# A change to a kernel

A Trainium2 kernel in raw Bass. Each change is traced through the code before it is run; then its result is given, and at the end why.

## The inputs

From the reference program:

~~~python
kernel_name = 'mk_hybrid_d1_jaxref_r8_8d0e67'
~~~

The reference program's inputs, by name, type and shape:

~~~text
L0_attn_a_x: float32 [1, 2048, 256]
L0_attn_a_Wq: float32 [256, 256]
L0_attn_a_Wk: float32 [64, 256]
L0_attn_a_Wv: float32 [64, 256]
L0_attn_a_Wo: float32 [256, 256]
L0_attn_a_bo: float32 [256]
L0_attn_a_q_norm_w: float32 [16]
L0_attn_a_k_norm_w: float32 [16]
L0_attn_b_Wa: float32 [256, 256]
L0_attn_b_Wx: float32 [256, 256]
L0_attn_b_ba: float32 [256]
L0_attn_b_bx: float32 [256]
L0_attn_b_Lam: float32 [256]
L0_ffn_gate_weight: float32 [64, 256]
L0_ffn_Wg: float32 [64, 176, 256]
L0_ffn_Wu: float32 [64, 176, 256]
L0_ffn_Wd: float32 [64, 256, 176]
L0_ffn_Sg: float32 [352, 256]
L0_ffn_Su: float32 [352, 256]
L0_ffn_Sd: float32 [256, 352]
~~~

## The kernel

This version passes the check below. Parts that the changes do not touch are left out, as marked.

~~~python
from contextlib import ExitStack
import numpy as np
import concourse.bass as bass
from concourse import mybir
F32 = mybir.dt.float32
BF16 = mybir.dt.bfloat16
U32 = mybir.dt.uint32
I32 = mybir.dt.int32
ALU = mybir.AluOpType
ACT = mybir.ActivationFunctionType
AX = mybir.AxisListType
P = 128
T, C = 2048, 256
NT = T // P
CT = 4
NC = NT // CT
CW = CT * P
CH = C // P
H, G, D = 16, 4, 16
# ... lines 20 to 22 left out
SOFT_CAP = 50.0
E, M, CAP, TOPK, NGRP, TOPG = 64, 176, 96, 6, 8, 3
MH = M // 2
MS = 352
SMS = [(0, 128), (128, 256), (256, MS)]
# ... lines 28 to 32 left out
EH = 4
NH = E // EH
RW = C + E + 4
VCOL = C + E
NACC = 4
YROWS = NACC * T + E
NXP = 2
K0 = NC - 1
# ... lines 41 to 45 left out
LN_EPS, RMS_EPS = 1e-5, 1e-6
def constants():
    p = np.arange(P)
    ident = np.eye(P)
    before = (p[:, None] < p[None, :]) * 1.0
# ... lines 51 to 73 left out
def hybrid_kernel(nc, x_d, wqkv_d, wo_d, bo_d, nw_d, gate_d, wgu_d, wd_d, sgu_d, sd_d, wab_d, bab_d,
                  const_d, cs_d, out_d, where):
    with ExitStack() as whole:
        def sem(name):
            return whole.enter_context(nc.semaphore(name))
        def keep(name, shape, dt=F32):
            return whole.enter_context(nc.sbuf_tensor(name, shape, dt))
        buf_d = [nc.dram_tensor(f"expert_in{f}", [E * CAP, RW], F32).ap() for f in range(2)]
        y_d = [nc.dram_tensor(f"expert_out{f}", [YROWS, C], F32).ap() for f in range(2)]
        buf_e = [b.rearrange("(e s) c -> s e c", s=CAP) for b in buf_d]
        xn_d = nc.dram_tensor("normed", [T, C], F32).ap()
# ... lines 85 to 95 stand in the diff
        sgu = keep("sgu", [P, CH, 2 * MS])
        sd = keep("sd", [P, SC, C])
        WovT = keep("WovT", [E, T])
        tri = keep("tri", [P, P], BF16)
        onesb = keep("onesb", [P, P], BF16)
        xp = [keep(f"xp{i}", [P, CT, RW]) for i in range(NXP)]
        didx = [keep(f"didx{i}", [P, CT, TOPK], U32) for i in range(NXP)]
# ... lines 103 to 125 left out
        def const(name):
            return consts[:, where[name][0]:where[name][1]]
        x_loaded = [sem(f"x_loaded{c}") for c in range(NC)]
        c_loaded, w_loaded, r_loaded, bo_loaded, wo_loaded, presets, zero_ready = map(
            sem, ("c_loaded", "w_loaded", "r_loaded", "bo_loaded", "wo_loaded", "presets", "zero_ready"))
        xna_ready, xnaT_psum, xnaT_ready, qkv_psum, qkv_copied, bias_added, sums_psum, vrep_ready = map(
            sem, ("xna_ready", "xnaT_psum", "xnaT_ready", "qkv_psum", "qkv_copied", "bias_added", "sums_psum", "vrep_ready"))
        early_exps, early_sel, early_tw, early_tanh = map(sem, ("early_exps", "early_sel", "early_tw", "early_tanh"))
        bab_loaded, wab_loaded = map(sem, ("bab_loaded", "wab_loaded"))
        tails_psum, tails_ready, parts_ready, spare_psum, spare_taken = map(
            sem, ("tails_psum", "tails_ready", "parts_ready", "spare_psum", "spare_taken"))
        scores_ready, tanh_done, exp_done, probs_used, av_copied = map(
            sem, ("scores_ready", "tanh_done", "exp_done", "probs_used", "av_copied"))
        cleared, weights2_loaded, out_stored = map(sem, ("cleared", "weights2_loaded", "out_stored"))
        rows_ready, rowsT_psum, rowsT_ready, logits_psum, shifted_ready, exps_ready = map(
            sem, ("rows_ready", "rowsT_psum", "rowsT_ready", "logits_psum", "shifted_ready", "exps_ready"))
        sel_ready, place_psum, placed, routed, tw_ready, tw_psum, last_taken, wov_copied = map(
            sem, ("sel_ready", "place_psum", "placed", "routed", "tw_ready", "tw_psum", "last_taken", "wov_copied"))
        shared_psum, shared_tanh, shared_act, shared_out, shared_added = map(
            sem, ("shared_psum", "shared_tanh", "shared_act", "shared_out", "shared_added"))
        dispatched = [sem(f"dispatched{i}") for i in range(NXP)]
        stored = [sem(f"stored{i}") for i in range(NXP)]
        last_index, last_rows, last_stored = map(sem, ("last_index", "last_rows", "last_stored"))
        w_ld = [sem(f"expert_weights{i}") for i in range(EU)]
        first_ld = [sem(f"first_weights{x}") for x in range(EX)]
        x_ld = [sem(f"expert_inputs{i}") for i in range(2)]
        xt_psum, xt_ready, gu_psum, gate_tanh, act_ready, down_psum, out_copied, meta_ready = map(
            sem, ("xt_psum", "xt_ready", "gu_psum", "gate_tanh", "act_ready", "down_psum", "out_copied", "meta_ready"))
        y_sent = [sem(f"y_sent{i}") for i in range(EU)]
# ... lines 155 to 186 stand in the diff
            dve.tensor_reduce(red[:], lg, AX.X, ALU.max)
            dve.drain()
            return dve.tensor_tensor(ex, lg, bcast(red[:], 2, [P, CT, E]), ALU.subtract)
        def best_experts(dve):
            dve.tensor_reduce(gs[:, :, 0:NGRP], ex.rearrange("p r (g e) -> p r g e", g=NGRP), AX.X, ALU.max)
            dve.tensor_reduce(rsum[:], ex, AX.X, ALU.add)
# ... lines 193 to 247 left out
        def dispatch_rows(pool, k):
            f, b = k // NC, k % NXP
            pool.wait_ge(rows_ready, k + 1)
            pool.wait_ge(routed, k + 1)
            for r in range(CT):
                for j in range(TOPK):
                    pool.indirect_dma_start(
                        out=buf_d[f], out_offset=bass.IndirectOffsetOnAxis(ap=didx[b][:, r, j:j + 1], axis=0),
                        in_=xp[b][:, r, :], in_offset=None, bounds_check=E * CAP - 1, oob_is_err=False)\
                        .then_inc(dispatched[b], 16)
        def store_normed(sp, k):
            sp.wait_ge(rows_ready, k + 1)
            sp.dma_start(xn_d.rearrange("(i p) c -> p i c", p=P)[:, (k % NC) * CT:(k % NC + 1) * CT, :],
                         xp[k % NXP][:, :, 0:C]).then_inc(stored[k % NXP], 16)
        with ExitStack() as ctx:
# ... lines 263 to 295 left out
            S0, AV0, BG0 = 0, 4, 6
# ... lines 297 to 309 left out
            def _(sp):
                xt = x_d.rearrange("(i p) c -> p i c", p=P)
                sp.dma_start(X[:, 0:CT, :], xt[:, 0:CT, :]).then_inc(x_loaded[0], 16)
                sp.dma_start(consts[:], const_d).then_inc(c_loaded, 16)
                sp.dma_start(wqkv[:], wqkv_d).then_inc(w_loaded, 16)
                for c in range(1, NC):
                    sp.dma_start(X[:, CT * c:CT * (c + 1), :], xt[:, CT * c:CT * (c + 1), :]).then_inc(x_loaded[c], 16)
# ... lines 317 to 332 left out
            def _(pool):
# ... lines 334 to 338 left out
                for c in range(NC):
                    pool.wait_ge(xna_ready, c + 1)
                    xc = X[:, CT * c:CT * (c + 1), :]
                    pool.tensor_tensor(xc, xc, bo[:].unsqueeze(1).to_broadcast([P, CT, C]), ALU.add).then_inc(bias_added, 1)
# ... lines 343 to 346 left out
            def _(pe):
# ... lines 348 to 419 left out
                def logits(k):
                    if k == 0:
                        pe.wait_ge(weights2_loaded, 48)
                    bank = spare_bank()
                    pe.wait_ge(spare_taken, rows_piece[k])
                    for r in range(CT):
                        for h in range(CH):
                            last = pe.matmul(PS[:, bank, r * E:(r + 1) * E], xnT[:, h, r * P:(r + 1) * P], wgate[:, h, :],
                                             start=(h == 0), stop=(h == CH - 1))
                    last.then_inc(spare_psum, 1)
                    logits_piece[k] = pieces
                def shared_in(k, m, j):
                    lo, hi = SMS[m]
                    bank = spare_bank()
                    for h in range(CH):
                        last = pe.matmul(PS[0:hi - lo, bank, :], sgu[:, h, MS * j + lo:MS * j + hi],
                                         xnT[:, h, :], start=(h == 0), stop=(h == CH - 1))
                    last.then_inc(spare_psum, 1)
                    if j == 0:
                        gate_piece[k, m] = pieces
                def place(k):
# ... lines 441 to 446 left out
                    for j in range(CT):
                        last = pe.matmul(PS[:, bank, CT * E:(CT + 1) * E], onesb[:], selb[:, j, :], start=(j == 0), stop=(j == CT - 1),
                                         skip_group_check=True)
                    last.then_inc(spare_psum, 1)
                def turn_over(k):
                    bank = spare_bank()
                    pe.wait_ge(early_tw, k + 1)
                    for r in range(CT):
                        last = pe.transpose(PS[:, bank, r * P:(r + 1) * P], tw[:, r, :], const("ident"))
                    last.then_inc(spare_psum, 1)
# ... lines 457 to 483 left out
                def scores(c, g, s):
                    n = first_step(c, g) + s
                    lo, diagonal = cols(c, s), s >= CT * c
# ... lines 487 to 570 left out
            def _(act):
# ... lines 572 to 583 left out
                def tanhs(c, g, s):
# ... lines 585 to 587 left out
                    for pr in range(2):
                        act.wait_ge(scores_ready, 2 * n + pr + 1)
                        act.activation(PR[:, n % 3, 2 * pr:2 * pr + 2, cols(c, s):CW], PS[:, S0 + 2 * pr:S0 + 2 * pr + 2, cols(c, s):CW], ACT.Tanh,
                                       scale=1.0 / (SOFT_CAP * D ** 0.5)).then_inc(tanh_done, 1)
# ... lines 592 to 597 left out
                def shared(k, m):
                    n = k * SC + m
                    w = SMS[m][1] - SMS[m][0]
                    act.wait_ge(spare_psum, gate_piece[k, m])
                    if n >= 2:
                        act.wait_ge(spare_taken, gate_piece[(n - 2) // SC, (n - 2) % SC])
                    act.activation(sth[0:w, n % 2, :], PS[0:w, BG0 + (gate_piece[k, m] - 1) % 2, :], ACT.Tanh, scale=0.5)\
                       .then_inc(early_tanh, 1)
                lo = None
                for c in range(NC):
                    for g in range(G):
                        for s in range(CT * (c + 1)):
# ... lines 610 to 613 left out
                            lo = cols(c, s)
# ... lines 615 to 623 left out
            def _(dve):
                hd = D // 2
                def statistics(t0, t1):
# ... lines 627 to 638 left out
                def roots(v, r, n):
                    dve.tensor_scalar(r.bitcast(I32), v.bitcast(I32), -0.5, float(0x5F3759DF), ALU.mult, ALU.add)
                    dve.drain()
                    for _ in range(3):
                        dve.tensor_tensor(n, r, r, ALU.mult)
                        dve.drain()
                        dve.scalar_tensor_tensor(n, n, -0.5, v, ALU.mult, ALU.mult)
                        dve.drain()
                        dve.scalar_tensor_tensor(r, n, 1.5, r, ALU.add, ALU.mult)
                        dve.drain()
                def normalize(c):
                    if c >= 2:
                        dve.wait_ge(xnaT_psum, c - 1)
                    for r in range(CT):
                        t = c * CT + r
                        last = dve.tensor_scalar(xna[c % 2][:, r, :], X[:, t, :], mva[:, t, 0:1], rsa[:, t:t + 1], ALU.subtract, ALU.mult)
                    last.then_inc(xna_ready, 1)
# ... lines 656 to 740 left out
                def norm_rows(k):
                    b = k % NXP
                    dve.drain()
                    row_statistics(dve, k)
                    if k >= NXP:
                        dve.wait_ge(dispatched[b], 16 * CT * TOPK * (k // NXP))
                        dve.wait_ge(stored[b], 16 * (k // NXP))
                    for r in range(CT):
                        last = normed(dve, k, r, xp[b][:, r, 0:C])
                    last.then_inc(rows_ready, 1)
# ... lines 751 to 757 left out
                def shared(k, m):
                    w = SMS[m][1] - SMS[m][0]
                    bank = spare_bank()
                    dve.wait_ge(early_tanh, k * SC + m + 1)
                    dve.drain()
                    dve.scalar_tensor_tensor(sta[0:w, :], sth[0:w, (k * SC + m) % 2, :], 1.0, PS[0:w, bank, :], ALU.add, ALU.mult)\
                       .then_inc(spare_taken, 1)
                    bank = spare_bank()
                    dve.drain()
                    dve.scalar_tensor_tensor(sact[0:w, m, :], PS[0:w, bank, :], 0.5, sta[0:w, :], ALU.mult, ALU.mult)\
                       .then_inc(spare_taken, 1)
                def choose(k):
                    dve.wait_ge(early_exps, k + 1)
                    best_experts(dve)
                    chosen(dve).then_inc(early_sel, 1)
                    chosen_weights(dve)
                def destinations(k):
                    if k == 0:
                        dve.memset(run[:], 0.0)
                        dve.memset(runlast[:], 0.0)
                        dve.drain()
                    bank = spare_bank()
                    counted(dve, PS[:, bank, :]).then_inc(spare_taken, 1)
                    slot_values(dve, k)
                    overflow(dve)
                    destination_rows(dve, k).then_inc(routed, 1)
                    overflow_weights(dve, k).then_inc(early_tw, 1)
                def take_over(k):
                    bank = spare_bank()
                    dve.tensor_copy(WovT[:, CW * k:CW * (k + 1)], PS[0:E, bank, :])
                    dve.tensor_reduce(runlast[:, 1:2], PS[E:2 * E, bank, :], AX.X, ALU.max).then_inc(spare_taken, 1)
# ... lines 789 to 791 left out
                def shared_add(k):
                    for i in range(2):
                        bank = spare_bank()
                        xc = X[:, CT * k + 2 * i:CT * k + 2 * i + 2, :].rearrange("p r n -> p (r n)")
                        dve.tensor_tensor(xc, xc, PS[:, bank, :], ALU.add).then_inc(spare_taken, 1)
# ... lines 797 to 804 left out
                dve.tensor_copy(identb[:], const("ident"))
                dve.tensor_copy(negm[:], const("neg"))
                dve.tensor_copy(tri[:], const("before"))
# ... lines 808 to 939 left out
        GB = place_at(0, NACC).rearrange("p (r n) -> p r n", r=CT)
        xr = place_at(NACC, 1).rearrange("p (r c) -> p r c", r=CT)
        xrT, ra_, ia_, qa_ = (place_at(NACC + i, 1).rearrange("p (h n) -> p h n", h=CH) for i in range(1, 5))
# ... lines 943 to 953 left out
        O95 = keep("O95", [E, C])
        result_width = CT * NACC * C
        late_results = [GB, WGU[:].rearrange("p e h m -> p (e h m)")[:, 0:result_width].rearrange("p (r n) -> p r n", r=CT),
# ... lines 957 to 963 stand in the diff
        def _(sp):
            sp.dma_start(bab[:], bab_d).then_inc(bab_loaded, 16)
# ... lines 966 to 972 left out
                sp.dma_start(wgu, wgu_d[e]).then_inc(loaded, 16)
                sp.dma_start(wd, wd_d[e]).then_inc(loaded, 16)
# ... lines 975 to 982 stand in the diff
                sp.wait_ge(tw_psum, NC * (f + 1) - K0)
                sp.wait_ge(shared_act, (NC * (f + 1) - K0) * SC)
                for e in range(SPARE, EX):
                    weights(f * E + e)
            def inputs(f, h):
                n = f * NH + h
# ... lines 989 to 995 left out
            def experts(f):
                for b in range(NXP):
                    sp.wait_ge(dispatched[b], 16 * CT * TOPK * chunks_in(b, NC * (f + 1)))
# ... lines 999 to 1003 left out
                for e in range(EX + EU, E):
                    if e % EH == 1 and e // EH + 1 < NH:
# ... lines 1006 to 1023 stand in the diff
                      .then_inc(late_ld[c][r] if f else y_ld[r], 16)
            for q in range(EU):
                weights(EX + q)
            first_spare(0)
            sp.dma_start(wab[:], wab_d).then_inc(wab_loaded, 16)
            store_normed(sp, K0)
            first_spare2(0)
# ... lines 1031 to 1041 stand in the diff
            first_spare2(1)
            last_slots(1)
            experts(1)
# ... lines 1045 to 1051 stand in the diff
        def _(pool):
            pool.memset(lrow[:, C:C + E], 1.0)
            pool.memset(lrow[:, VCOL:RW], 0.0)
            pool.drain()
            pool.tensor_copy(lrow[:, VCOL:VCOL + 1], const("lastv")[0:E, :])
            pool.drain()
            def last_slot(f):
                for b in range(NXP):
                    pool.wait_ge(stored[b], 16 * chunks_in(b, NC * (f + 1)))
# ... lines 1061 to 1066 left out
            def send(f, e):
# ... lines 1068 to 1071 left out
                pool.wait_ge(out_copied, i + 1)
                if e >= NACC:
                    pool.wait_ge(y_sent[(i - NACC) % EU], 16 * ((i - NACC) // EU + 1))
# ... lines 1075 to 1086 left out
                experts(f)
        @block.tensor
        def _(pe):
# ... lines 1090 to 1096 stand in the diff
                last.then_inc(rowsT_psum, 1)
            def logits(k):
                n = k - K0
                pe.wait_ge(rowsT_ready, n + 1)
                if n:
                    pe.wait_ge(last_taken, n)
                    pe.wait_ge(wov_copied, n)
                for r in range(CT):
                    for h in range(CH):
                        last = pe.matmul(PS[:, LG, r * E:(r + 1) * E], xnT[:, h, r * P:(r + 1) * P], wgate[:, h, :],
                                         start=(h == 0), stop=(h == CH - 1))
                last.then_inc(logits_psum, 1)
            def shared_in(k, m):
                n = k - K0
                lo, hi = SMS[m]
                if m:
                    pe.wait_ge(shared_act, n * SC + m)
                elif n:
                    pe.wait_ge(shared_added, n)
                for j in range(2):
                    for h in range(CH):
                        last = pe.matmul(PS[0:hi - lo, S0 + j, :], sgu[:, h, MS * j + lo:MS * j + hi],
                                         xnT[:, h, :], start=(h == 0), stop=(h == CH - 1))
                last.then_inc(shared_psum, 1)
# ... lines 1121 to 1128 left out
            def place(k):
# ... lines 1130 to 1137 left out
                for j in range(CT):
                    last = pe.matmul(PS[:, PL, CT * E:(CT + 1) * E], onesb[:], selb[:, j, :], start=(j == 0), stop=(j == CT - 1),
                                     skip_group_check=True)
                last.then_inc(place_psum, 1)
            def turn_over(k):
                pe.wait_ge(tw_ready, k - K0 + 1)
                pe.wait_ge(shifted_ready, k - K0 + 1)
                for r in range(CT):
                    last = pe.transpose(PS[:, LG, r * P:(r + 1) * P], tw[:, r, :], const("ident"))
                last.then_inc(tw_psum, 1)
            def experts(f):
# ... lines 1149 to 1152 left out
                if f:
                    pe.wait_ge(x3_ready, NC)
                def turn(h):
                    n = f * NH + h
                    pe.wait_ge(x_ld[h % 2], 16 * (n // 2 + 1))
                    if n >= 2:
                        pe.wait_ge(xt_ready, n - 1)
# ... lines 1160 to 1164 left out
                def gate_up(e):
# ... lines 1166 to 1168 left out
                    pe.wait_ge(xt_ready, f * NH + h + 1)
# ... lines 1170 to 1176 left out
                def down(e):
                    i = f * E + e
                    pe.wait_ge(act_ready, i + 1)
                    if i >= 2:
                        pe.wait_ge(out_copied, i - 1)
# ... lines 1182 to 1187 left out
                for e in range(E):
                    gate_up(e)
                    if e % EH == 1 and e // EH + 1 < NH:
                        turn(e // EH + 1)
# ... lines 1192 to 1217 stand in the diff
                    pe.wait_ge(out_copied, 2 * E)
                for r in range(CT):
# ... lines 1220 to 1239 stand in the diff
                    for h in range(CH):
                        last = pe.matmul(PS[:, A0 + n % 2, :], wab[:, h, P * j:P * (j + 1)], xrT[:, h, :],
                                         start=(h == 0), stop=(h == CH - 1))
                    last.then_inc(gates_psum, 1)
            def turn_state(c):
                pe.wait_ge(state_ready, c + 1)
                pe.wait_ge(gates_tanh, 4 * c + 4)
                for r in range(CT):
                    for h in range(CH):
                        last = pe.transpose(PS[:, A0 + r // 2, (r % 2) * C + h * P:(r % 2) * C + (h + 1) * P],
                                            qa_[:, h, r * P:(r + 1) * P], const("ident"))
                last.then_inc(state_psum, 1)
            turn_rows(K0)
            logits(K0)
            shared_in(K0, 0)
            place(K0)
            shared_in(K0, 1)
            turn_over(K0)
# ... lines 1258 to 1281 stand in the diff
                combine_late(c)
        @block.scalar
        def _(act):
            act.wait_ge(lam_abs, 1)
            act.activation(lam[:, 1, :], lam[:, 0, :], ACT.Exp, scale=-1.0).then_inc(lam_exp, 1)
            def turned_rows(k):
                n = k - K0
                act.wait_ge(rowsT_psum, n + 1)
                if n:
                    act.wait_ge(shared_psum, n * SC)
                act.activation(xnT[:], PS[:, T0:T0 + 2, :], ACT.Copy).then_inc(rowsT_ready, 1)
            def scores(k):
                act.wait_ge(shifted_ready, k - K0 + 1)
                act.activation(ex, ex, ACT.Exp).then_inc(exps_ready, 1)
            def shared(k, m):
                n = (k - K0) * SC + m
                w = SMS[m][1] - SMS[m][0]
                act.wait_ge(shared_psum, n + 1)
                if n >= 2:
                    act.wait_ge(shared_act, n - 1)
                act.activation(sth[0:w, n % 2, :], PS[0:w, S0, :], ACT.Tanh, scale=0.5).then_inc(shared_tanh, 1)
            def over_weights(k):
# ... lines 1304 to 1310 stand in the diff
                    n = f * NH + h
                    act.wait_ge(xt_psum, n + 1)
# ... lines 1313 to 1315 left out
                    last.then_inc(xt_ready, 1)
                def gate(e):
# ... lines 1318 to 1321 left out
                    act.activation(gth[:, e % 2, :], PS[0:MH, 4 + e % 2, 0:2 * CAP], ACT.Tanh, scale=0.5).then_inc(gate_tanh, 1)
                def out(e):
# ... lines 1324 to 1330 left out
                    act.activation(ob[:, i % EU, :], PS[0:CAP, 6 + e % 2, 0:C], ACT.Copy,
                                   scale=wslot[:, n % 4, j:j + 1]).then_inc(out_copied, 1)
                turned(0)
                for e in range(E):
                    gate(e)
                    if e % EH == 1 and e // EH + 1 < NH:
                        turned(e // EH + 1)
# ... lines 1338 to 1361 stand in the diff
            shared(K0, 0)
            shared(K0, 1)
            over_weights(K0)
            shared(K0, 2)
# ... lines 1366 to 1385 stand in the diff
            dve.memset(hc[:], 0.0)
            dve.wait_ge(bab_loaded, 16)
            L = bab[:, 2, :]
            dve.scalar_tensor_tensor(lam[:, 0, :], L, -1.0, L, ALU.mult, ALU.max).then_inc(lam_abs, 1)
            dve.tensor_scalar(lam[:, 4, :], bab[:, 0, :], 0.5, None, ALU.mult)
            dve.tensor_scalar(lam[:, 5, :], bab[:, 1, :], 0.5, None, ALU.mult)
            def lambdas():
# ... lines 1393 to 1401 left out
                for d in (13, 11, 9, 7, 5, 3, 1):
                    dve.tensor_tensor(lam[:, 3, :], lam[:, 3, :], lam[:, 2, :], ALU.mult)
                    dve.drain()
                    dve.tensor_scalar(lam[:, 3, :], lam[:, 3, :], 1.0 / d, None, ALU.add)
                    dve.drain()
                dve.scalar_tensor_tensor(lam[:, 1, :], lam[:, 1, :], 2.0, lam[:, 3, :], ALU.mult, ALU.mult)
                dve.tensor_scalar(lam[:, 2, :], L, -1.0, 0.0, ALU.mult, ALU.max)
                dve.drain()
# ... lines 1410 to 1415 stand in the diff
                row_statistics(dve, k % NC)
                dve.wait_ge(dispatched[b], 16 * CT * TOPK * (k // NXP))
                dve.wait_ge(stored[b], 16 * (k // NXP))
                if k - NXP >= K0:
                    dve.wait_ge(rowsT_psum, k - NXP - K0 + 1)
                for r in range(CT):
                    last = normed(dve, k % NC, r, xp[b][:, r, 0:C])
                last.then_inc(rows_ready, 1)
            def shared(k, m):
                n = (k - K0) * SC + m
                w = SMS[m][1] - SMS[m][0]
                dve.wait_ge(shared_tanh, n + 1)
                if m == 0 and k > K0:
                    dve.wait_ge(shared_out, k - K0)
                dve.drain()
                dve.scalar_tensor_tensor(sta[0:w, :], sth[0:w, n % 2, :], 1.0, PS[0:w, S0, :], ALU.add, ALU.mult)
                dve.drain()
                dve.scalar_tensor_tensor(sact[0:w, m, :], PS[0:w, S0 + 1, :], 0.5, sta[0:w, :], ALU.mult, ALU.mult)\
                   .then_inc(shared_act, 1)
            def shared_add(k):
                c = k % NC
                dve.wait_ge(shared_out, k - K0 + 1)
                xc = X[:, CT * c:CT * (c + 1), :].rearrange("p r n -> p (r n)")
                dve.tensor_tensor(xc, xc, PS[:, S0:S0 + 2, :].rearrange("p b n -> p (b n)"), ALU.add).then_inc(shared_added, 1)
                dve.drain()
            def shift(k):
                dve.wait_ge(logits_psum, k - K0 + 1)
                shifted(dve, PS[:, LG, 0:CT * E].rearrange("p (r e) -> p r e", r=CT)).then_inc(shifted_ready, 1)
            def choose(k):
                n = k - K0
                dve.wait_ge(exps_ready, n + 1)
                best_experts(dve)
                if n:
# ... lines 1449 to 1455 stand in the diff
                    dve.memset(runlast[:], 0.0)
                    dve.drain()
# ... lines 1458 to 1463 stand in the diff
                destination_rows(dve, k).then_inc(routed, 1)
                overflow_weights(dve, k).then_inc(tw_ready, 1)
            def last_tokens(k):
                dve.wait_ge(tw_psum, k - K0 + 1)
                dve.tensor_reduce(runlast[:, 1:2], PS[E:2 * E, LG, :], AX.X, ALU.max).then_inc(last_taken, 1)
                dve.drain()
                dve.tensor_tensor(runlast[:, 0:1], runlast[:, 0:1], runlast[:, 1:2], ALU.max)
                dve.drain()
                if k % NC == NC - 1:
                    dve.tensor_scalar(lidx[:], runlast[:, 0:1], -1.0, 0.0, ALU.add, ALU.max).then_inc(last_index, 1)
# ... lines 1474 to 1486 left out
            def experts(f):
                slot_meta(f, 0)
                for e in range(E):
                    i = f * E + e
                    if e % EH == 2 and e // EH + 1 < NH:
# ... lines 1492 to 1496 left out
                    dve.scalar_tensor_tensor(gta[:], gth[:, e % 2, :], 1.0, bank[:, 0:2 * CAP], ALU.add, ALU.mult)
                    dve.drain()
# ... lines 1499 to 1509 stand in the diff
                    dve.wait_ge(late_ld[c][r], 16)
                    tables = rows[:, r, :].rearrange("p (j q n) -> p j q n", j=NACC // 2, q=2)
                    dve.tensor_tensor(tables[:, :, 0, :], tables[:, :, 0, :], tables[:, :, 1, :], ALU.add)
                dve.drain()
                dve.tensor_tensor(rows[:, :, 0:C], rows[:, :, 0:C], rows[:, :, 2 * C:3 * C], ALU.add)
                dve.drain()
                xc = X[:, CT * c:CT * (c + 1), :]
                dve.tensor_tensor(xc, xc, rows[:, :, 0:C], ALU.add).then_inc(late_summed, 1)
                dve.drain()
# ... lines 1519 to 1536 stand in the diff
                dve.wait_ge(root_ready, c + 1)
                dve.drain()
                dve.scalar_tensor_tensor(ia_, qa_, 0.5, ia_, ALU.mult, ALU.mult)
                dve.drain()
                for h in range(CH):
                    last = dve.tensor_tensor_scan(qa_[:, h, :], ra_[:, h, :], ia_[:, h, :], hc[:, h:h + 1], ALU.mult, ALU.add)
                last.then_inc(state_ready, 1)
                dve.drain()
                dve.tensor_copy(hc[:], qa_[:, :, CW - 1])
            def recur_add(c):
                dve.wait_ge(state_psum, c + 1)
                xc = X[:, CT * c:CT * (c + 1), :].rearrange("p r n -> p (r n)")
                dve.tensor_tensor(xc, xc, PS[:, A0:A0 + 2, :].rearrange("p b n -> p (b n)"), ALU.add).then_inc(x3_ready, 1)
                dve.drain()
            norm_rows(K0)
# ... lines 1552 to 1557 stand in the diff
            last_tokens(K0)
# ... lines 1559 to 1588 stand in the diff
                combine_late(c)
def kernel(**inputs):
# ... lines 1591 to 1623 left out
~~~

## The check

Each version is built for the chip and then run in the instruction-level simulator with its race detector on. The run must end, and the outputs must be finite and agree with the reference within bounds. A version can fail by a data race, a semaphore race, a deadlock, NaN or inf, wrong values, a read of memory that it has not written, or a refusal by the build. The simulator fills memory that was never written with NaN and refuses most reads of bytes that still belong to an earlier tile.

## Change 1, to the kernel above

~~~diff
--- before.py
+++ after.py
@@ -85,11 +85,12 @@
         PS = whole.enter_context(nc.psum_tensor("PS", [P, 8, 512], F32))
         X = keep("X", [P, NT, C])
         xnT = keep("xnT", [P, CH, CW])
-        st = keep("st", [P, CT, 6])
-        mv = keep("mv", [P, CT, 2])
-        ve = keep("ve", [P, CT])
-        rstd = keep("rstd", [P, CT])
-        nt = keep("nt", [P, CT])
+        st = keep("st", [P, 2 * CT, 6])
+        mv = keep("mv", [P, 2 * CT, 2])
+        ve = keep("ve", [P, 2 * CT])
+        rstd = keep("rstd", [P, 2 * CT])
+        nt = keep("nt", [P, 2 * CT])
+        shift_by = keep("shift_by", [P, 2 * CT])
         consts = keep("consts", [P, const_d.shape[1]])
         identb = keep("identb", [P, P], BF16)
         wgate = keep("wgate", [P, CH, E])
@@ -155,32 +156,38 @@
         y_ld = [sem(f"y_loaded{i}") for i in range(CT)]
         late_ld = [[sem(f"late_loaded{c}_{i}") for i in range(CT)] for c in range(NC)]
         late_psum, late_summed = map(sem, ("late_psum", "late_summed"))
-        o95_loaded, sum_psum, combined = map(sem, ("o95_loaded", "sum_psum", "combined"))
-        xr_ready, xrT_psum, xrT_ready, gates_psum, gates_tanh, decay_ready, square_ready = map(
-            sem, ("xr_ready", "xrT_psum", "xrT_ready", "gates_psum", "gates_tanh", "decay_ready", "square_ready"))
+        o95_loaded, ov_psum, ov_added, results_free, combined, stats_ready = map(
+            sem, ("o95_loaded", "ov_psum", "ov_added", "results_free", "combined", "stats_ready"))
+        xr_ready, xrT_psum, xrT_ready, gates_psum, gates_tanh, decay_ready = map(
+            sem, ("xr_ready", "xrT_psum", "xrT_ready", "gates_psum", "gates_tanh", "decay_ready"))
         root_ready, input_ready, state_ready, state_psum, x3_ready, lam_abs, lam_exp = map(
             sem, ("root_ready", "input_ready", "state_ready", "state_psum", "x3_ready", "lam_abs", "lam_exp"))
         def bcast(ap, axis, shape):
             return ap.unsqueeze(axis).to_broadcast(shape)
-        def row_statistics(dve, c):
-            for r in range(CT):
-                dve.bn_stats(st[:, r, :], X[:, c * CT + r, :])
-            dve.drain()
-            for r in range(CT):
-                dve.bn_aggr(mv[:, r, :], st[:, r, :])
-            dve.drain()
-            dve.tensor_scalar(ve[:], mv[:, :, 1], LN_EPS, None, ALU.add)
-            dve.drain()
-            dve.tensor_scalar(rstd[:].bitcast(I32), ve[:].bitcast(I32), -0.5, float(0x5F3759DF), ALU.mult, ALU.add)
-            dve.tensor_scalar(ve[:], ve[:], -0.5, None, ALU.mult)
+        def row_statistics(dve, first, second=None):
+            lo, hi = 0 if first is not None else CT, CT if second is None else 2 * CT
+            for j, c in enumerate((first, second)):
+                if c is not None:
+                    for r in range(CT):
+                        dve.bn_stats(st[:, j * CT + r, :], X[:, c * CT + r, :])
+            dve.drain()
+            for i in range(lo, hi):
+                dve.bn_aggr(mv[:, i, :], st[:, i, :])
+            dve.drain()
+            v, r, n = ve[:, lo:hi], rstd[:, lo:hi], nt[:, lo:hi]
+            dve.tensor_scalar(v, mv[:, lo:hi, 1], LN_EPS, None, ALU.add)
+            dve.drain()
+            dve.tensor_scalar(r.bitcast(I32), v.bitcast(I32), -0.5, float(0x5F3759DF), ALU.mult, ALU.add)
+            dve.tensor_scalar(v, v, -0.5, None, ALU.mult)
             dve.drain()
             for _ in range(3):
-                dve.tensor_tensor(nt[:], rstd[:], rstd[:], ALU.mult)
-                dve.drain()
-                dve.tensor_tensor(nt[:], nt[:], ve[:], ALU.mult)
-                dve.drain()
-                dve.scalar_tensor_tensor(rstd[:], nt[:], 1.5, rstd[:], ALU.add, ALU.mult)
-                dve.drain()
+                dve.tensor_tensor(n, r, r, ALU.mult)
+                dve.drain()
+                dve.tensor_tensor(n, n, v, ALU.mult)
+                dve.drain()
+                dve.scalar_tensor_tensor(r, n, 1.5, r, ALU.add, ALU.mult)
+                dve.drain()
+            return dve.scalar_tensor_tensor(shift_by[:, lo:hi], mv[:, lo:hi, 0], -1.0, r, ALU.mult, ALU.mult)
         def normed(dve, c, r, dst):
             return dve.tensor_scalar(dst, X[:, c * CT + r, :], mv[:, r, 0:1], rstd[:, r:r + 1], ALU.subtract, ALU.mult)
         def shifted(dve, lg):
@@ -957,7 +964,7 @@
                         WD_space[:, 0:result_width].rearrange("p (r n) -> p r n", r=CT), GB]
         hc = keep("hc", [P, CH])
         lam = keep("lam", [P, 8, CH])
-        T0, A0, LG, PL, S0 = 0, 2, 4, 5, 6
+        T0, A0, LG, PL, S0, V0 = 0, 2, 4, 4, 5, 7
         x_rows = out_d.rearrange("(i p) c -> p i c", p=P)
         block = whole.enter_context(nc.Block())
         @block.sync
@@ -975,8 +982,7 @@
             def first_spare(f):
                 if f:
                     sp.wait_ge(x3_ready, NC)
-                    sp.wait_ge(sum_psum, CT * NC)
-                    sp.wait_ge(combined, NC)
+                    sp.wait_ge(results_free, NC)
                 for e in range(SPARE):
                     weights(f * E + e)
             def first_spare2(f):
@@ -1006,18 +1012,17 @@
                         inputs(f, e // EH + 1)
                     weights(f * E + e)
             def results(f, c):
-                n = NC * f + c
                 if c == 0:
                     for q in range(EU):
                         sp.wait_ge(y_sent[q], 16 * (E // EU) * (f + 1))
                     sp.dma_start(O95[:], y_d[f][NACC * T:YROWS, :]).then_inc(o95_loaded, 16)
+                if f == 0 and c:
+                    sp.wait_ge(results_free, c)
+                if f and c == 0:
+                    sp.wait_ge(results_free, NC)
+                if f and c == NC - 1:
+                    sp.wait_ge(late_summed, 1)
                 for r in range(CT):
-                    if f == 0 and c:
-                        sp.wait_ge(sum_psum, CT * (n - 1) + r + 1)
-                    if f and c == 0:
-                        sp.wait_ge(sum_psum, CT * (NC - 1) + r + 1)
-                    if f and c == NC - 1:
-                        sp.wait_ge(late_summed, 1)
                     i = CT * c + r
                     results_tile = late_results[c][:, r, :] if f else GB[:, r, :]
                     sp.dma_start(results_tile, y_d[f][NACC * P * i:NACC * P * (i + 1), :].rearrange("(p k) c -> p (k c)", k=NACC))\
@@ -1031,11 +1036,12 @@
             last_slots(0)
             experts(0)
             results(0, 0)
+            results(0, 1)
             for q in range(EU):
                 weights(E + EX + q)
-            for c in range(1, NC):
-                results(0, c)
             for c in range(NC - 1):
+                if c + 2 < NC:
+                    results(0, c + 2)
                 store_normed(sp, NC + c)
             first_spare(1)
             store_normed(sp, NC + K0)
@@ -1045,7 +1051,7 @@
             for c in range(NC):
                 results(1, c)
             for c in range(NC):
-                sp.wait_ge(combined, NC + c + 1)
+                sp.wait_ge(combined, c + 1)
                 sp.dma_start(x_rows[:, CT * c:CT * (c + 1), :], X[:, CT * c:CT * (c + 1), :]).then_inc(out_stored, 16)
             sp.wait_ge(out_stored, 16 * NC)
         @block.gpsimd
@@ -1090,7 +1096,7 @@
             def turn_rows(k):
                 pe.wait_ge(rows_ready, k + 1)
                 if k >= NC:
-                    pe.wait_ge(xrT_ready, k - NC + 1)
+                    pe.wait_ge(xrT_ready, min(k - NC + 2, NC))
                 for h in range(CH):
                     for r in range(CT):
                         last = pe.transpose(PS[:, T0 + h, r * P:(r + 1) * P], xp[k % NXP][:, r, h * P:(h + 1) * P], const("ident"))
@@ -1192,26 +1198,20 @@
                     if e:
                         down(e - 1)
                 down(E - 1)
-            def combine(f, c):
-                n = NC * f + c
-                if c:
-                    if f:
-                        pe.wait_ge(combined, n)
-                    else:
-                        pe.wait_ge(x3_ready, c)
+            def overflow_rows(c, half):
+                n = 2 * c + half
+                if n:
+                    pe.wait_ge(ov_added, n)
                 else:
-                    pe.wait_ge(xt_ready, NH * (f + 1))
-                    pe.wait_ge(o95_loaded, 16 * (f + 1))
-                for r in range(CT):
-                    acc = PS[:, A0 + r // 2, (r % 2) * C:(r % 2 + 1) * C]
-                    pe.wait_ge(y_ld[r], 16 * (n + 1))
-                    for j in range(NACC):
-                        pe.matmul(acc, const("ident"), GB[:, r, j * C:(j + 1) * C], start=(j == 0), stop=False, skip_group_check=True)
-                    pe.matmul(acc, WovT[:, (CT * c + r) * P:(CT * c + r + 1) * P], O95[:], start=False, stop=True,
-                              skip_group_check=True).then_inc(sum_psum, 1)
+                    pe.wait_ge(o95_loaded, 16)
+                    pe.wait_ge(out_copied, E)
+                for r in (2 * half, 2 * half + 1):
+                    last = pe.matmul(PS[:, V0, (r % 2) * C:(r % 2 + 1) * C], WovT[:, (CT * c + r) * P:(CT * c + r + 1) * P], O95[:],
+                                     start=True, stop=True, skip_group_check=True)
+                last.then_inc(ov_psum, 1)
             def combine_late(c):
                 if c >= 2:
-                    pe.wait_ge(combined, NC + c - 1)
+                    pe.wait_ge(combined, c - 1)
                 elif c == 0:
                     pe.wait_ge(xt_ready, NH * 2)
                     pe.wait_ge(o95_loaded, 32)
@@ -1220,20 +1220,22 @@
                     acc = PS[:, 4 * (c % 2) + r // 2, (r % 2) * C:(r % 2 + 1) * C]
                     last = pe.matmul(acc, WovT[:, (CT * c + r) * P:(CT * c + r + 1) * P], O95[:], start=True, stop=True, skip_group_check=True)
                 last.then_inc(late_psum, 1)
-            def gates(c):
+            def turn_recur(c):
                 pe.wait_ge(xr_ready, c + 1)
                 if c:
-                    pe.wait_ge(rowsT_ready, NC + c - K0)
+                    pe.wait_ge(rowsT_ready, NC + c - 1 - K0)
                 else:
                     pe.wait_ge(xt_ready, NH)
                 for h in range(CH):
                     for r in range(CT):
                         last = pe.transpose(PS[:, T0 + h, r * P:(r + 1) * P], xr[:, r, h * P:(h + 1) * P], const("ident"))
                 last.then_inc(xrT_psum, 1)
+            def gates(c):
                 pe.wait_ge(xrT_ready, c + 1)
-                if c == 0:
+                if c:
+                    pe.wait_ge(x3_ready, c)
+                else:
                     pe.wait_ge(wab_loaded, 16)
-                pe.wait_ge(combined, c + 1)
                 for n, j in enumerate(GATES):
                     if n >= 2:
                         pe.wait_ge(gates_tanh, 4 * c + n - 1)
@@ -1258,24 +1260,30 @@
             shared_in(K0, 2)
             shared_down(K0)
             experts(0)
+            for half in range(2):
+                overflow_rows(0, half)
             for c in range(NC + 1):
                 k = NC + c - 1
                 if c < NC:
-                    combine(0, c)
+                    turn_recur(c)
                 if c:
                     turn_rows(k)
-                    logits(k)
-                    shared_in(k, 0)
                 if c < NC:
                     gates(c)
                 if c:
+                    logits(k)
+                if c + 1 < NC:
+                    for half in range(2):
+                        overflow_rows(c + 1, half)
+                if c:
+                    shared_in(k, 0)
                     place(k)
                     shared_in(k, 1)
-                    shared_in(k, 2)
-                    turn_over(k)
                 if c < NC:
                     turn_state(c)
                 if c:
+                    turn_over(k)
+                    shared_in(k, 2)
                     shared_down(k)
             experts(1)
             for c in range(NC):
@@ -1304,7 +1312,7 @@
                 f, c = k // NC, k % NC
                 act.wait_ge(tw_psum, k - K0 + 1)
                 if f:
-                    act.wait_ge(sum_psum, CT * (c + 1))
+                    act.wait_ge(ov_psum, 2 * (c + 1))
                 act.activation(WovT[:, CW * c:CW * (c + 1)], PS[0:E, LG, :], ACT.Copy).then_inc(wov_copied, 1)
             def experts(f):
                 def turned(h):
@@ -1338,24 +1346,49 @@
                     if e:
                         out(e - 1)
                 out(E - 1)
-            def gates(c):
+            def normalize(c):
+                k = NC + c - 1
+                act.wait_ge(stats_ready, c + 1)
+                if c < NC:
+                    if c:
+                        act.wait_ge(xrT_psum, c)
+                    for r in range(CT):
+                        last = act.activation(xr[:, r, :], X[:, CT * c + r, :], ACT.Identity, scale=rstd[:, r:r + 1], bias=shift_by[:, r:r + 1])
+                    last.then_inc(xr_ready, 1)
+                if c:
+                    b = k % NXP
+                    act.wait_ge(dispatched[b], 16 * CT * TOPK * (k // NXP))
+                    act.wait_ge(stored[b], 16 * (k // NXP))
+                    if k - NXP >= K0:
+                        act.wait_ge(rowsT_psum, k - NXP - K0 + 1)
+                    for r in range(CT):
+                        last = act.activation(xp[b][:, r, 0:C], X[:, CT * (c - 1) + r, :], ACT.Identity,
+                                              scale=rstd[:, CT + r:CT + r + 1], bias=shift_by[:, CT + r:CT + r + 1])
+                    last.then_inc(rows_ready, 1)
+            def turned_recur(c):
                 act.wait_ge(xrT_psum, c + 1)
                 if c:
                     act.wait_ge(input_ready, c)
                     act.wait_ge(gates_psum, 4 * c)
                 act.activation(xrT, PS[:, T0:T0 + 2, :], ACT.Copy).then_inc(xrT_ready, 1)
+            def gates(c):
                 if c:
                     act.wait_ge(state_ready, c)
                 for n, j in enumerate(GATES):
                     act.wait_ge(gates_psum, 4 * c + n + 1)
                     act.activation((ra_ if j < 2 else ia_)[:, j % 2, :], PS[:, A0 + n % 2, :], ACT.Tanh, scale=0.5,
                                    bias=lam[:, 4 + j // 2, j % 2:j % 2 + 1]).then_inc(gates_tanh, 1)
+            def decays(c):
                 act.wait_ge(gates_tanh, 4 * c + 4)
+                if c:
+                    act.wait_ge(x3_ready, c)
+                for h in range(CH):
+                    act.activation(qa_[:, h, :], ra_[:, h, :], ACT.Exp, scale=lam[:, 7, h:h + 1], bias=lam[:, 7, h:h + 1])
                 for h in range(CH):
                     last = act.activation(ra_[:, h, :], ra_[:, h, :], ACT.Exp, scale=lam[:, 6, h:h + 1], bias=lam[:, 6, h:h + 1])
                 last.then_inc(decay_ready, 1)
             def roots(c):
-                act.wait_ge(square_ready, c + 1)
+                act.wait_ge(decay_ready, c + 1)
                 act.activation(qa_, qa_, ACT.Sqrt, scale=-1.0, bias=1.0).then_inc(root_ready, 1)
             turned_rows(K0)
             scores(K0)
@@ -1366,20 +1399,24 @@
             experts(0)
             for c in range(NC + 1):
                 k = NC + c - 1
+                normalize(c)
+                if c < NC:
+                    turned_recur(c)
                 if c:
                     turned_rows(k)
-                    shared(k, 0)
+                if c < NC:
+                    gates(c)
+                    decays(c)
+                if c:
                     scores(k)
                 if c < NC:
-                    gates(c)
-                if c:
+                    roots(c)
+                    act.preload_act_table(ACT.Exp)
+                if c:
+                    shared(k, 0)
                     shared(k, 1)
-                if c < NC:
-                    roots(c)
-                if c:
+                    over_weights(k)
                     shared(k, 2)
-                    over_weights(k)
-            act.preload_act_table(ACT.Exp)
             experts(1)
         @block.vector
         def _(dve):
@@ -1410,6 +1447,7 @@
                 dve.tensor_tensor(lam[:, 1, :], lam[:, 1, :], lam[:, 2, :], ALU.add)
                 dve.drain()
                 dve.tensor_scalar(lam[:, 6, :], lam[:, 1, :], -4.0, None, ALU.mult)
+                dve.tensor_scalar(lam[:, 7, :], lam[:, 1, :], -8.0, None, ALU.mult)
                 dve.drain()
             def norm_rows(k):
                 b = k % NXP
@@ -1449,7 +1487,7 @@
                     dve.wait_ge(place_psum, n)
                 chosen(dve).then_inc(sel_ready, 1)
                 chosen_weights(dve)
-            def destinations(k):
+            def slots(k):
                 n = k - K0
                 if k == NC:
                     dve.memset(run[:], 0.0)
@@ -1458,6 +1496,8 @@
                 dve.wait_ge(place_psum, n + 1)
                 counted(dve, PS[:, PL, :]).then_inc(placed, 1)
                 slot_values(dve, k)
+            def destinations(k):
+                n = k - K0
                 if n:
                     dve.wait_ge(tw_psum, n)
                 overflow(dve)
@@ -1499,11 +1539,6 @@
                     dve.scalar_tensor_tensor(ha[:, e % 2, :, :].rearrange("p m s -> p (m s)"), bank[:, 2 * CAP:4 * CAP], 0.5,
                                              gta[:], ALU.mult, ALU.mult).then_inc(act_ready, 1)
                     dve.drain()
-            def combine(f, c):
-                dve.wait_ge(sum_psum, CT * (NC * f + c + 1))
-                xc = X[:, CT * c:CT * (c + 1), :].rearrange("p r n -> p (r n)")
-                dve.tensor_tensor(xc, xc, PS[:, A0:A0 + 2, :].rearrange("p b n -> p (b n)"), ALU.add).then_inc(combined, 1)
-                dve.drain()
             def combine_late(c):
                 rows = late_results[c]
                 for r in range(CT):
@@ -1519,18 +1554,31 @@
                 dve.wait_ge(late_psum, c + 1)
                 xf = xc.rearrange("p r n -> p (r n)")
                 dve.tensor_tensor(xf, xf, PS[:, 4 * (c % 2):4 * (c % 2) + 2, :].rearrange("p b n -> p (b n)"), ALU.add).then_inc(combined, 1)
-            def recur_rows(c):
-                row_statistics(dve, c)
-                if c:
-                    dve.wait_ge(xrT_psum, c)
+            def statistics(c):
+                if c:
+                    dve.wait_ge(xr_ready, c)
+                if c >= 2:
+                    dve.wait_ge(rows_ready, NC + c - 1)
+                dve.drain()
+                row_statistics(dve, c if c < NC else None, c - 1 if c else None).then_inc(stats_ready, 1)
+            def add_results(c):
                 for r in range(CT):
-                    last = normed(dve, c, r, xr[:, r, :])
-                last.then_inc(xr_ready, 1)
+                    dve.wait_ge(y_ld[r], 16 * (c + 1))
+                    tables = GB[:, r, :].rearrange("p (j q n) -> p j q n", j=NACC // 2, q=2)
+                    dve.tensor_tensor(tables[:, :, 0, :], tables[:, :, 0, :], tables[:, :, 1, :], ALU.add)
+                dve.drain()
+                dve.tensor_tensor(GB[:, :, 0:C], GB[:, :, 0:C], GB[:, :, 2 * C:3 * C], ALU.add)
+                dve.drain()
+                xc = X[:, CT * c:CT * (c + 1), :]
+                dve.tensor_tensor(xc, xc, GB[:, :, 0:C], ALU.add).then_inc(results_free, 1)
+            def add_overflow(c):
+                dve.drain()
+                for half in range(2):
+                    dve.wait_ge(ov_psum, 2 * c + half + 1)
+                    xc = X[:, CT * c + 2 * half:CT * c + 2 * half + 2, :].rearrange("p r n -> p (r n)")
+                    dve.tensor_tensor(xc, xc, PS[:, V0, :], ALU.add).then_inc(ov_added, 1)
             def recur_inputs(c):
-                dve.wait_ge(decay_ready, c + 1)
-                if c:
-                    dve.wait_ge(state_psum, c)
-                dve.tensor_tensor(qa_, ra_, ra_, ALU.mult).then_inc(square_ready, 1)
+                dve.wait_ge(gates_tanh, 4 * c + 4)
                 dve.wait_ge(xrT_ready, c + 1)
                 dve.scalar_tensor_tensor(ia_, ia_, 1.0, xrT, ALU.add, ALU.mult).then_inc(input_ready, 1)
             def recur_states(c):
@@ -1552,6 +1600,7 @@
             lambdas()
             shift(K0)
             choose(K0)
+            slots(K0)
             destinations(K0)
             shared(K0, 0)
             shared(K0, 1)
@@ -1559,30 +1608,33 @@
             shared(K0, 2)
             shared_add(K0)
             experts(0)
+            add_results(0)
+            add_overflow(0)
             for c in range(NC + 1):
                 k = NC + c - 1
-                if c:
-                    norm_rows(k)
-                if c < NC:
-                    combine(0, c)
-                    recur_rows(c)
+                statistics(c)
+                if c + 1 < NC:
+                    add_results(c + 1)
                 if c:
                     shift(k)
-                    shared(k, 0)
-                    choose(k)
                 if c < NC:
                     recur_inputs(c)
                 if c:
-                    destinations(k)
-                    shared(k, 1)
+                    choose(k)
+                if c + 1 < NC:
+                    add_overflow(c + 1)
                 if c < NC:
                     recur_states(c)
                 if c:
-                    shared(k, 2)
-                    last_tokens(k)
+                    slots(k)
                 if c < NC:
                     recur_add(c)
                 if c:
+                    destinations(k)
+                    shared(k, 0)
+                    shared(k, 1)
+                    last_tokens(k)
+                    shared(k, 2)
                     shared_add(k)
             experts(1)
             for c in range(NC):
~~~

### Trace

1. Diff, hunk by hunk.
 - Statistics tiles `st`, `mv`, `ve`, `rstd`, `nt` double to 2*CT rows, and `shift_by` is new.
 - Semaphores: `sum_psum` and `square_ready` go; `ov_psum`, `ov_added`, `results_free`, `stats_ready` come.
 - `row_statistics` handles one or two chunks and returns the writer of `shift_by`.
 - PSUM names: PL joins LG on bank 4, S0 becomes 5 and 6, V0 is 7.
 - SP: `first_spare`, `results`, their order, and the final `combined` counts.
 - PE: `turn_rows` wait, `overflow_rows` for `combine`, `turn_recur` split from `gates`, new loop order.
 - ACT: `normalize`, `turned_recur`, `decays`, the `ov_psum` wait, new loop order.
 - DVE: lam row 7, `slots` split from `destinations`, `statistics`, `add_results`, `add_overflow`, new loop order.

2. Statistics. With `first` only, lo,hi = 0,4; with both, 0,8; at c=NC, 4,8. The bn_stats rows, bn_aggr rows and the slices agree. `shift_by` = mv * -1 * rstd, so Identity with scale rstd and bias shift_by gives (x-mean)*rstd. The last Newton step is followed by `dve.drain()` before `shift_by` reads r. Both ACT operands are per-partition [P,1] values, a form the Trainium skill's ScalarE page gives for scale and bias. Is rstd overwritten while ACT still reads it? `statistics(c)` waits `xr_ready, c` and, from c=2, `rows_ready, NC + c - 1`; at c=2 that is 5, the count after normalize(1). Those waits close it.

3. Bank 4 now carries logits, placement and the transposed weights. Does place(k) overwrite logits still being read? DVE's `choose` starts after `exps_ready`, which ACT raises after `shifted_ready`, so the logits have been read before `sel_ready`. The wait at the head of place is left out. `turn_over` waits `tw_ready`, after `counted` on DVE; the next logits wait for `last_taken, n` and `wov_copied, n`. The visible chain is ordered.

4. Bank 5 is now shared with experts' gate_up at `4 + e % 2`. gate_up(1) comes before down(0) on PE, so down's `act_ready` does not protect shared_add(K0)'s read of bank 5. The opening waits of PE's experts(f) are left out; this stays undecided.

5. Bank 7. overflow_rows(0,0) waits `out_copied, E`, after the last down output was read. Later halves wait `ov_added, n`: (0,1) needs 1, (1,0) needs 2, (1,1) needs 3. Both matmuls of a half use start=True on disjoint 256-column halves; the second clears bits and not data, as the Trainium skill's PSUM page states, and nothing accumulates there. `over_weights` replaces a chunk of WovT only after `ov_psum` reaches 2*(c+1).

6. T0, banks 0 and 1. Order: recur0, recur1, rows4, recur2, rows5, recur3, rows6, rows7. recur1 follows gates(0), which waited `xrT_ready, 1`. rows4 waits min(2,4)=2. recur2 waits rowsT_ready 2. rows7 waits xrT_ready 4, and logits(6) already waited rowsT_ready 4. All reads precede the next write.

7. GB. results(0,1) waits results_free 1, raised by add_results(0) before the loop. add_results(1) at c=0 raises 2, releasing results(0,2); add_results(2) at c=1 raises 3 for results(0,3). No circle appears here.

8. Decay. lam row 7 is -8 times the base where row 6 is -4 times it, so qa_ = exp(...) equals the old square. decays(c) waits `x3_ready, c`, so turn_state(c-1) has read qa_. roots waits `decay_ready, c + 1`. The values agree with the former ones.

9. The loop at c=0 by hand. PE: turn_recur(0), gates(0), overflow_rows(1,0) and (1,1), turn_state(0). DVE: statistics(0), add_results(1), recur_inputs(0), add_overflow(1), recur_states(0), recur_add(0). turn_state(0) needs state_ready 1 from recur_states(0); recur_add(0) needs state_psum 1. All shared pieces are under `if c`, so this trip completes with x3_ready at 1.

10. The loop at c=1, k=4, n=k-K0=4-3=1. PE: turn_recur(1), turn_rows(4), gates(1), logits(4), overflow_rows(2,0), overflow_rows(2,1), shared_in(4,0), place(4), shared_in(4,1), turn_state(1), turn_over(4), shared_in(4,2), shared_down(4). DVE: statistics(1), add_results(2), shift(4), recur_inputs(1), choose(4), add_overflow(2), recur_states(1), slots(4), recur_add(1), destinations(4), shared(4,0), shared(4,1).

11. Can shared_in(4,1) be reached and passed? shared_in(4,0) waits `shared_added, n` = 1, raised for K0. shared_in(4,1) runs `pe.wait_ge(shared_act, n * SC + m)`; SC has three entries in SMS, so the target is 3+1=4. K0's three shared pieces leave shared_act at 3. The fourth increment comes only from DVE's shared(4,0), whose second product ends `.then_inc(shared_act, 1)`.

12. What stands before shared(4,0) on DVE? recur_add(1), with `dve.wait_ge(state_psum, c + 1)` = 2. c=0 left state_psum at 1. Its second increment ends turn_state(1), which PE issues after shared_in(4,1). PE thus waits for DVE's shared(4,0), and DVE waits for PE's turn_state(1).

13. Could another source raise either count? The first block's `shared` on DVE raises spare_taken, not shared_act; state_psum is raised only in turn_state. In the old order DVE ran shared(k,0) and shared(k,1) before recur_add(c), so the same wait was met. Moving recur_add ahead while leaving shared_in(k,1) ahead of turn_state closes the circle.

14. Remaining: `combined` counts restart at 0, and the late waits c-1 and c+1 match. first_spare(1) waits x3_ready 4 and results_free 4, which cover the GB and scan reads.

15. Forecast: the circle at c=1 does not depend on timing: PE should stop at shared_act 3 of 4, DVE at state_psum 1 of 2. The bank 5 question rests on unseen waits and ranks below it. A hang is the expected first failure.

Verdict before the run: it deadlocks (chance of passing: 3 in 100).

### Result

The version deadlocked.

~~~text
DeadlockException: Deadlock detected!
simulate(): machine quiescent with 22 timeline(s) still parked — deadlock:
  Core 0: DVE waits for PE, PE waits for DVE.
  Core 0: DVE is stuck at I-11850 (TensorTensor, kernel.py:1597): state_psum (Sem241) is 1 and must be >= 2. PE I-8416 (Matmult, kernel.py:1251) would add 1, but comes 12 instructions after I-8403, where PE is stuck; 2 more instructions would add to it.
  Core 0: PE is stuck at I-8403 (Matmult, kernel.py:1124): shared_act (Sem154) is 3 and must be >= 4. DVE I-11868 (TensorScalarPtr, kernel.py:1471) would add 1, but comes 16 instructions after I-11850, where DVE is stuck; 11 more instructions would add to it.
  Core 0: PL is stuck at I-6469 (RegisterMove, just before kernel.py:261): routed (Sem147) is 4 and must be >= 5. DVE I-11860 (TensorScalarPtr, kernel.py:250) would add 1, but comes 9 instructions after I-11850, where DVE is stuck; 3 more instructions would add to it.
  Core 0: SP is stuck at I-5795 (DMACopy, kernel.py:267): rows_ready (Sem138) is 5 and must be >= 6. ACT I-104
~~~

## Trying a fix

Steps 11 to 13 found this: PE I-8403, held at shared_act 3 of 4, is `shared_in(4, 1)`; DVE I-11850, held at state_psum 1 of 2, is `recur_add(1)`. PE must issue `turn_state(c)` before `shared_in(k, 1)`, which keeps the early `recur_add`.

~~~diff
--- before.py
+++ after.py
@@ -1279,8 +1279,8 @@
                     shared_in(k, 0)
                     place(k)
-                    shared_in(k, 1)
                 if c < NC:
                     turn_state(c)
                 if c:
+                    shared_in(k, 1)
                     turn_over(k)
                     shared_in(k, 2)
~~~

`turn_state(1)` needs only `state_ready` and `gates_tanh`, both raised without a shared piece of chunk 4. `recur_add(1)` then passes, and `shared(4, 0)` releases `shared_in(4, 1)`; `turn_over` still precedes `last_tokens` and `shared_in(k, 2)`. No count changes. The main risk is the bank 5 question of step 4: `gate_up(1)` against `shared_add`, which rests on left-out waits and could appear as a race. Chance of passing: 69 in 100.

The patched version passed the check.

The run confirms that the reordered PE calls remove the deadlock in the simulator; the patched version was not run on a chip. The patch cures the fault and keeps the early `recur_add`. It gives up issuing `shared_in(k, 1)` ahead of the wait for `state_ready`. "PE must" is too strong: DVE could issue `shared(k, 0)` before `recur_add(c)` instead. No race was reported on bank 5, but its closing line stays unseen.

## Why change 1 failed

The rule is that a wait cannot be met by work queued behind a wait of the other engine that itself needs work queued behind the first. The order comes from the code. The Trainium skill gives matmuls in program order, VectorE strict FIFO, and unsatisfiable semaphore waits as a cause of hangs. Before the change, DVE's shared products preceded its recurrence add, which protected these lines. A chip would hang too (not run).

The trace in hindsight. Steps 10 to 12 decided it, and step 13 correctly names the old order that met the wait.

Step 4 rested on the left-out opening waits of PE's `experts(f)`. The patched version keeps that bank 5 layout, and the race detector did not object there. This answers the doubt for the simulator but shows no closing line and settles nothing about a chip. Step 3 likewise left the head of `place` unread. Step 15's ranking holds, since the cycle needs no particular timing.

To carry over. When calls are reordered on one engine or more, list each engine's new order, in a loop for each kind of trip, and check that no wait can be met only by a call that is queued, directly or through waits of other engines, behind that same wait.
